# A change to a kernel

A Trainium2 kernel in Tile for eight cores. Each change is traced through the code before it is run; then its result is given, and at the end why.

## The inputs

From the reference program:

~~~python
kernel_name = 'mk_prb_d1_jaxref_r8_d7edf2'
_drawn_inputs = setup_float32
def setup_float32(seed: int=0):
    np.random.seed(seed)
    _w = jnp.asarray
    def _L0_attn_setup():
        import jax, jax.numpy as jnp
        import numpy as np
        B, S, E, H = (2, 256, 256, 16)
        D = E // H
        NEG = -1e+30
        def alibi_slopes(n_heads):
            return jnp.asarray(2.0 ** (-8.0 * np.arange(1, n_heads + 1) / n_heads), dtype=jnp.float32)
        key = jax.random.key(0)
        ks = jax.random.split(key, 5)
        sc = 0.02
        return {'x': jax.random.normal(ks[0], (B, S, E), dtype=jnp.float32), 'Wq': jax.random.normal(ks[1], (E, E), dtype=jnp.float32) * sc, 'Wk': jax.random.normal(ks[2], (E, E), dtype=jnp.float32) * sc, 'Wv': jax.random.normal(ks[3], (E, E), dtype=jnp.float32) * sc, 'Wo': jax.random.normal(ks[4], (E, E), dtype=jnp.float32) * sc, 'bo': jnp.zeros((E,), dtype=jnp.float32)}
    _L0_attn_in = _L0_attn_setup()
    def _L0_ffn_setup():
        import jax, jax.numpy as jnp
        import numpy as np
        TOP_K = 2
        key = jax.random.key(0)
        ks = jax.random.split(key, 4)
        G, S, F, E, H = (4, 256, 256, 8, 256)
        return {'x': jax.random.normal(ks[0], (G, S, F), dtype=jnp.float32), 'router_logits': jax.random.normal(ks[1], (F, E), dtype=jnp.float32) * 0.02, 'gating_einsum': jax.random.normal(ks[2], (E, 2, H, F), dtype=jnp.float32) * 0.02, 'linear': jax.random.normal(ks[3], (E, H, F), dtype=jnp.float32) * 0.02, 'per_expert_scale': jnp.ones((E,), dtype=jnp.float32), 'router_scale': jnp.ones((F,), dtype=jnp.float32)}
    _L0_ffn_in = _L0_ffn_setup()
    _d = {'L0_attn_x': _L0_attn_in['x'], 'L0_attn_Wq': _L0_attn_in['Wq'], 'L0_attn_Wk': _L0_attn_in['Wk'], 'L0_attn_Wv': _L0_attn_in['Wv'], 'L0_attn_Wo': _L0_attn_in['Wo'], 'L0_attn_bo': _L0_attn_in['bo'], 'L0_ffn_router_logits': _L0_ffn_in['router_logits'], 'L0_ffn_gating_einsum': _L0_ffn_in['gating_einsum'], 'L0_ffn_linear': _L0_ffn_in['linear'], 'L0_ffn_per_expert_scale': _L0_ffn_in['per_expert_scale'], 'L0_ffn_router_scale': _L0_ffn_in['router_scale']}
    _x0 = _d['L0_attn_x']
    _d['L0_attn_x'] = jax.random.normal(jax.random.fold_in(jax.random.key(0), 1), (4, 1024, 256), dtype=_x0.dtype)
    del _x0
    return _d
def setup_float32(seed=0):
    import zlib
    import numpy as np
    out = dict(_drawn_inputs(seed))
    spreads = {'L0_attn_bo': (0.0, 0.1),
     'L0_ffn_per_expert_scale': (1.0, 0.6),
     'L0_ffn_router_scale': (1.0, 0.6)}
    factors = {'L0_attn_Wq': 8.0,
     'L0_attn_Wk': 8.0,
     'L0_attn_Wv': 3.573,
     'L0_attn_Wo': 3.581,
     'L0_ffn_router_logits': 5.078,
     'L0_ffn_gating_einsum': 4.379,
     'L0_ffn_linear': 4.382}
    for name, (base, spread) in spreads.items():
        noise = np.random.default_rng([zlib.crc32(name.encode()), seed]).standard_normal(out[name].shape)
        drawn = base * np.exp(spread * noise) if base else spread * noise
        out[name] = jnp.asarray(drawn.astype(out[name].dtype))
    for name, factor in factors.items():
        out[name] = (out[name] * factor).astype(out[name].dtype)
    return out
def setup_inputs():
    return {k: jnp.asarray(v).astype(jnp.bfloat16) for k, v in setup_float32(0).items()}
~~~

## The kernel

This version passes the check below. Lines that stand in the diff are not repeated here, as marked.

~~~python
import numpy as np
import ml_dtypes
import concourse.bass as bass
from concourse import mybir
BF = mybir.dt.bfloat16
F32 = mybir.dt.float32
ACT = mybir.ActivationFunctionType
OP = mybir.AluOpType
AX = mybir.AxisListType
PE = mybir.EngineType.PE
ACTE = mybir.EngineType.Activation
NH = 16
NSTEEP = 4
LAST = 3
TOK = np.concatenate([np.arange(0, 128, 2), np.arange(1, 128, 2)])
def input_shard_spec():
    return {"L0_attn_x": (("core_a", "core_b"), None, None)}
def _alibi_factors():
    a = 2.0 ** (-8.0 * np.arange(1, NH + 1) / NH) / 4.0
    tok = (np.arange(8)[None, :] * 128 + TOK[:, None]).astype(np.float64)
    f = np.zeros((128, 8, 28), np.float32)
    for h in range(NSTEEP):
        for v in range(4):
            f[:, :, h * 4 + v] = np.exp(np.minimum(a[h] * (tok - (256 * v + 128)), 60.0))
    for h in range(NSTEEP, NH):
        f[:, :, 12 + h] = np.exp(a[h] * (tok - 512))
    return f
def _masks():
    m = np.zeros((2, 128, 64), np.float32)
    for par in range(2):
        m[par] = TOK[:, None] <= 2 * np.arange(64)[None, :] + par
    return np.concatenate([m, m], axis=2).astype(ml_dtypes.bfloat16)
def _relative():
    tok = (np.arange(8)[:, None] * 128 + TOK[None, :]).reshape(-1)
    r = tok[None, None, :] - 768.0 - 2 * np.arange(128)[None, :, None] - np.arange(2)[:, None, None]
    return np.where(r <= 0, r, -1e30).astype(np.float32)
def _slot(h, j):
    return h * 4 + j if h < NSTEEP else 12 + h
def kernel(tc, ins, outs):
# ... lines 40 to 46 stand in the diff
    i_dram = nc.inline_tensor(c16, name="ident_c")
# ... lines 48 to 55 stand in the diff
        def load_x(eng, c):
            eng.dma_start(out=xn_[:, 2 * c:2 * c + 2, :], in_=xv[:, c])
        load_x(nc.sync, 0)
        load_x(nc.scalar, 1)
        load_x(nc.scalar, 3)
        load_x(nc.sync, 2)
        eps_t = sb.tile([128, 3], F32, name="eps_t")
        nc.vector.memset(eps_t[:, 0:1], 1e-5)
        nc.vector.memset(eps_t[:, 1:2], 256e-11)
        nc.scalar.activation(eps_t[:, 2:3], eps_t[:, 0:1], ACT.Sqrt)
        zer = sb.tile([128, 512], BF, name="zer")
        nc.vector.memset(zer[:], 0.0)
        ones = sb.tile([128, 128], BF, name="ones")
        nc.vector.memset(ones[:], 1.0)
        c16t = sb.tile([128, 128], BF, name="c16t")
        nc.sync.dma_start(out=c16t[:], in_=i_dram[:, :])
        ident = c16t[:, 0:128]
        wk_ = sb.tile([128, 2, 256], BF, name="wkk")
        wq_ = sb.tile([128, 2, 256], BF, name="wqq")
        wv_ = sb.tile([128, 2, 256], BF, name="wvv")
        wo_ = sb.tile([128, 2, 256], BF, name="woo")
# ... lines 77 to 92 stand in the diff
        nc.gpsimd.dma_start(out=rs[:], in_=ins["L0_ffn_router_scale"].rearrange("(k p o) -> p k o", p=128, o=1))
        pes = sb.tile([128, 8], BF, name="pes")
        nc.gpsimd.dma_start(out=pes[:], in_=ins["L0_ffn_per_expert_scale"][:].partition_broadcast(128))
        xrT = sb.tile([128, 2, 1024], BF, name="xrT")
        for h in range(2):
            nc.sync.dma_start_transpose(out=xrT[:, :, 512 * h:512 * h + 512], in_=x[0, 512 * h:512 * h + 512, :])
        wg = sb.tile([128, 8, 2, 512], BF, name="wg")
        ge = ins["L0_ffn_gating_einsum"]
        def load_gates(e):
            nc.sync.dma_start_transpose(out=wg[:, e], in_=ge[e].rearrange("two h f -> (two h) f"))
        for e in range(6):
            load_gates(e)
        pwarm = psS.tile([128, 1024], F32, name="pwarm", tag="S")
        for i in range(11):
# ... lines 107 to 114 stand in the diff
            nc.vector.memset(b[:].rearrange("p (a c) -> p a c", c=256)[:, :, 0:64], 0.0)
        for b in PB[1]:
# ... lines 117 to 125 stand in the diff
        srt = sb.tile([128, 8], F32, name="srt")
        xnn = sb.tile([128, 8, 256], BF, name="xnn")
# ... lines 128 to 134 stand in the diff
            nc.vector.bn_stats(st6[:, a, :], xn_[:, a, :])
            nc.vector.bn_stats(st6[:, b, :], xn_[:, b, :])
            nc.vector.bn_aggr(mv[:, a, :], st6[:, a, :])
            nc.vector.bn_aggr(mv[:, b, :], st6[:, b, :])
            nc.scalar.activation(sd[:, a:b + 1], mv[:, a:b + 1, 1], ACT.Sqrt, bias=eps_t[:, 0:1])
            if c == 3:
                nc.scalar.activation(srt[:], mv[:, :, 1], ACT.Sqrt, scale=256.0 * (1 + 1e-6), bias=eps_t[:, 1:2])
        def lnorm(c):
            a, b = 2 * c, 2 * c + 1
            nc.vector.reciprocal(sd[:, a:b + 1], sd[:, a:b + 1])
            if c < 2:
                nc.vector.scalar_tensor_tensor(nmr[:, b:b + 1], mv[:, b, 0:1], -1.0, sd[:, b:b + 1], OP.mult, OP.mult)
                nc.scalar.activation(xnn[:, b, :], xn_[:, b, :], ACT.Identity, scale=sd[:, b:b + 1], bias=nmr[:, b:b + 1])
            else:
                nc.gpsimd.tensor_scalar(xnn[:, b, :], xn_[:, b, :], mv[:, b, 0:1], sd[:, b:b + 1], OP.subtract, OP.mult)
            nc.vector.tensor_scalar(xnn[:, a, :], xn_[:, a, :], mv[:, a, 0:1], sd[:, a:a + 1], OP.subtract, OP.mult)
        def trans(c):
            pt = psG.tile([128, 2, 256], BF, name="pt", tag="g")
            for t in range(2):
                for k in range(2):
                    nc.tensor.transpose(pt[:, k].rearrange("p (s t i) -> p t s i", t=2, i=64)[:, t], xnn[:, 2 * c + t, k * 128:k * 128 + 128], ident)
            nc.scalar.activation(xT[:, :, 256 * c:256 * c + 256], pt[:], ACT.Copy)
        def own(c):
            nc.vector.tensor_copy(
                xoT[:, :, 128 * c:128 * c + 128].rearrange("p k (t i) -> p k t i", i=64),
                xT[:, :, 256 * c:256 * c + 256].rearrange("p k (t i) -> p k t i", i=128)[:, :, :, bass.ds(par * 64, 64)])
        pks = {}
        def kq_mm(c):
            cs = slice(128 * c, 128 * c + 128)
            pk = pks[c] = psS.tile([128, 1024], F32, name="pk", tag="S")
            for g in range(2):
                for k in range(2):
                    nc.tensor.matmul(pk[:, g * 256:(g + 1) * 256], wk_[:, k, g * 128:(g + 1) * 128], xT[:, k, 256 * c:256 * c + 256], start=(k == 0), stop=(k == 1), skip_group_check=True)
            for g in range(2):
                for k in range(2):
                    nc.tensor.matmul(pk[:, 512 + g * 128:512 + (g + 1) * 128], wq_[:, k, g * 128:(g + 1) * 128], xoT[:, k, cs], start=(k == 0), stop=(k == 1), skip_group_check=True)
# ... lines 171 to 184 stand in the diff
                for k in range(2):
                    nc.tensor.matmul(pv[:, u, :], xT[:, k, t * 128:(t + 1) * 128], wv_[:, k], start=(k == 0), stop=(k == 1), skip_group_check=True)
            nc.vector.tensor_tensor(
                V[:, 2 * c:2 * c + 2, 16:28, 0:16], pv[:, :, 64:256].rearrange("p t (h d) -> p t h d", d=16),
                ff[:, 2 * c:2 * c + 2, 16:28].unsqueeze(3).broadcast_to((128, 2, 12, 16)), OP.mult)
            for u in range(2):
                t = 2 * c + u
                nc.vector.tensor_tensor(
                    V[:, t, 0:16, 0:16].rearrange("p (h v) d -> p h v d", v=4)[:, :, c:4],
                    pv[:, u, 0:64].rearrange("p (h d) -> p h d", d=16).unsqueeze(2).broadcast_to((128, 4, 4 - c, 16)),
                    ff[:, t, 0:16].rearrange("p (h v) -> p h v", v=4)[:, :, c:4].unsqueeze(3).broadcast_to((128, 4, 4 - c, 16)), OP.mult)
        wr2 = sb.tile([128, 2, 2, 8], BF, name="wr2")
        lg = sb.tile([128, 4, 8], F32, name="lg")
        mx = sb.tile([128, 4, 8], F32, name="mx")
        th = sb.tile([128, 4], F32, name="th")
        w_bf = sb.tile([128, 8, 4], BF, name="w_bf")
        def router_weights():
            rsf = sb.tile([128, 2], F32, name="rsf")
            nc.vector.tensor_copy(rsf[:], rs[:, :, 0])
# ... lines 204 to 210 stand in the diff
                if step == 0:
                    for k in range(2):
                        nc.tensor.matmul(pc[:], ones[:], wr2[:, k], start=(k == 0), stop=(k == 1))
                    cm = sb.tile([128, 8], F32, name="cm")
                    nc.vector.tensor_reduce(cm[:], pc[:].rearrange("p two e -> p e two"), AX.X, OP.add)
# ... lines 216 to 222 stand in the diff
            nc.vector.reciprocal(srt[:], srt[:])
            lga = sb.tile([128, 4, 16], F32, name="lga")
            nc.vector.tensor_reduce(lga[:].rearrange("p c (t e) -> p c t e", e=8), pl[:].rearrange("p c t two e -> p c t e two"), AX.X, OP.add)
            nc.vector.tensor_copy(lg[:], lga[:, :, bass.ds(par * 8, 8)])
            ix = sb.tile([128, 4, 8], mybir.dt.uint32, name="ix")
            for t in range(4):
                nc.vector.max(mx[:, t], lg[:, t])
                nc.vector.max_index(ix[:, t], mx[:, t], lg[:, t])
            nc.vector.tensor_tensor(th[:], mx[:, :, 0], mx[:, :, 1], OP.subtract)
            nc.vector.tensor_tensor(th[:], th[:], srt[:].rearrange("p (c two) -> p c two", two=2)[:, :, bass.ds(par, 1)].rearrange("p c o -> p (c o)"), OP.mult)
            ixf = sb.tile([128, 4, 2], F32, name="ixf")
            nc.vector.tensor_copy(ixf[:], ix[:, :, 0:2])
            oh = sb.tile([128, 2, 4, 8], F32, name="oh")
            for s in range(2):
                nc.vector.tensor_tensor(oh[:, s], ixf[:, :, s].unsqueeze(2).broadcast_to((128, 4, 8)), iota8.unsqueeze(1).broadcast_to((128, 4, 8)), OP.is_equal)
            nc.vector.tensor_tensor(df[:, 0], oh[:, 0], oh[:, 1], OP.add)
            nc.vector.tensor_tensor(df[:, 1], oh[:, 0], oh[:, 1], OP.subtract)
        def router_tanh():
            nc.scalar.activation(th[:], th[:], ACT.Tanh, scale=0.5)
            nc.vector.tensor_tensor(df[:, 1], df[:, 1], th[:].unsqueeze(2).broadcast_to((128, 4, 8)), OP.mult)
            nc.vector.tensor_tensor(df[:, 0], df[:, 0], df[:, 1], OP.add)
# ... lines 244 to 250 stand in the diff
            nc.sync.dma_start(out=w_scr[:, :].rearrange("e (c n) -> (e c) n", n=128), in_=wT[:])
        def wb_load():
            for q in range(2):
                nc.sync.dma_start(out=wb[:, 4 * q:4 * q + 4], in_=w_scr[4 * q:4 * q + 4, :].partition_broadcast(128))
        gg = sb.tile([128, 16, 512], BF, name="gg")
        hh = sb.tile([128, 16, 512], BF, name="hh")
        def gate_half(u, half, direct=False):
            e, m = u // 2, u % 2
            c0 = 256 * half + 128 * m
            pg = psG.tile([128, 512], F32, name="pg", tag="g")
            for k in range(2):
                nc.tensor.matmul(pg[:], wg[:, e, k, c0:c0 + 128], xoT[:, k], start=(k == 0), stop=(k == 1))
            if half:
                nc.vector.tensor_tensor(hh[:, u], pg[:], wb[:, e], OP.mult)
                if direct:
                    nc.vector.tensor_tensor(hh[:, u], hh[:, u], gg[:, u], OP.mult)
            elif direct:
# ... lines 268 to 297 stand in the diff
            count[kind] += 1
            w = (256, 512, 768, 1024)[j]
            nh = len(heads)
            Pv = P[:, 0:nh * w].rearrange("p (a b) -> p a b", b=w)
            Sv = ps[:, 0:nh * w].rearrange("p (a b) -> p a b", b=w)
            nc.scalar.activation(Pv[:, :, 64:w], Sv[:, :, 64:w], ACT.Exp, scale=0.25)
            eng.tensor_tensor(Pv[:, :, 64:192], Pv[:, :, 64:192], msk[:].unsqueeze(1).broadcast_to((128, nh, 128)), OP.mult)
            return P
        st = {}
        def start_acc(j):
            pc = psC.tile([128, 16, 18], F32, name="pc", tag="c")
            nc.tensor.matmul(pc[:].rearrange("p h d -> p (h d)"), zer[:, 0:128], zer[:, 0:288], start=True, stop=False, skip_group_check=True)
            st[j] = pc
        def pv_tile(j, heads, P):
            if j not in st:
                start_acc(j)
            w = (256, 512, 768, 1024)[j]
            for i, h in enumerate(heads):
                for t in range(2 * j + 2):
                    o = i * w + (256 + 128 * t if t < 2 * j else 128 if t == 2 * j else 0)
                    nc.tensor.matmul(st[j][:, h, :], P[:, o:o + 128], V[:, t, _slot(h, j), :], start=False, stop=(t == 2 * j + 1), skip_group_check=True)
        def norm(j):
            pc = st[j]
            rc = wk.tile([128, 16], F32, name="rc")
            nc.vector.reciprocal(rc[:], pc[:, :, 16])
            cn = wk.tile([128, 16, 16], BF, name="cn", bufs=4)
            nc.vector.tensor_tensor(cn[:], pc[:, :, 0:16], rc[:].unsqueeze(2).broadcast_to((128, 16, 16)), OP.mult)
            nc.vector.tensor_copy(lall[:, j], pc[:, :, 16:18])
            return cn
        def check(j):
            ok = wk.tile([128, 3, 16], F32, name="ok")
            nc.vector.tensor_scalar(ok[:, 0], lall[:, j, :, 0], 1e-25, None, OP.is_ge)
            nc.vector.tensor_scalar(ok[:, 1], lall[:, j, :, 0], 1e30, None, OP.is_le)
            nc.vector.scalar_tensor_tensor(ok[:, 2], lall[:, j, :, 0], 1e30, lall[:, j, :, 1], OP.mult, OP.is_ge)
            nc.vector.tensor_reduce(good[:, j:j + 1], ok[:], AX.XY, OP.min)
# ... lines 333 to 347 stand in the diff
            for k in range(2):
                nc.tensor.matmul(po[:], cTs[j][:, k], wo_[:, k], start=False, stop=(k == 1), skip_group_check=True)
            nc.vector.tensor_tensor(fin[j][:, 0:256], po[:], xb[:, j], OP.add)
            cc.remote_dma_broadcast_einops(every[j][:], fin[j][:], remote_sem=cc.sems[j], repeat="R p f -> S p R f")
        def store(j, cc):
            cc.wait_inc(cc.sems[j], 16, acquire=[every[j][:]])
            nc.sync.dma_start(out=outv[j], in_=every[j][:].rearrange("p (b two) f -> p b (two f)", two=2))
# ... lines 355 to 392 stand in the diff
            nc.sync.dma_start(out=lin[:], in_=ins["L0_ffn_linear"].rearrange("e (k p) f -> p e k f", p=128))
# ... lines 394 to 410 stand in the diff
                    for k in range(2):
                        nc.tensor.matmul(pgs[half], wg[:, e, k, c0:c0 + 128], xoT[:, k], start=(k == 0), stop=(k == 1))
                nc.scalar.activation(gg[:, u], pgs[0], ACT.Gelu_apprx_tanh)
                nc.vector.tensor_tensor(hh[:, u], pgs[1], wb[:, e], OP.mult)
                nc.vector.tensor_tensor(hh[:, u], hh[:, u], gg[:, u], OP.mult)
# ... lines 416 to 422 stand in the diff
        trans(0)
        own(0)
        kq_mm(0)
# ... lines 426 to 485 stand in the diff
            cc.remote_dma_broadcast_einops(flags[:], mine[:], remote_sem=cc.sems[4], repeat="R p f -> S p R f")
            finish(3, cc)
            for j in range(4):
# ... lines 489 to 495 stand in the diff
        flagi = sb.tile([1, 1], mybir.dt.int32, name="flagi")
        nc.vector.tensor_copy(flagi[:], flag[:])
        fv = nc.values_load(flagi[0:1, 0:1], min_val=0, max_val=1024)
        with tc.If(fv < 1024):
            rel = sb.tile([128, 1024], F32, name="rel")
            nc.sync.dma_start(out=rel[:], in_=rel_dram[bass.ds(par, 1)].rearrange("o p j -> (o p) j"))
            Vf = sb.tile([128, 8, 16, 18], BF, name="Vf")
            nc.gpsimd.memset(Vf[:], 1.0)
            for t in range(8):
                pv = psG.tile([128, 256], F32, name="pvf", tag="g")
                for k in range(2):
                    nc.tensor.matmul(pv[:], xT[:, k, t * 128:(t + 1) * 128], wv_[:, k], start=(k == 0), stop=(k == 1))
                nc.vector.tensor_copy(Vf[:, t, :, 0:16], pv[:].rearrange("p (h d) -> p h d", d=16))
            with tc.collective(replica_groups=[list(range(8))], shared_outs=[e_[:] for e_ in every], sems=4) as cc:
                for j in range(4):
# ... lines 511 to 521 stand in the diff
                        nc.vector.tensor_reduce(mxr[:, 0:1], sc[:, 0:n], AX.X, OP.max)
                        nc.vector.tensor_scalar(mxr[:, 1:2], mxr[:, 0:1], -0.25, None, OP.mult)
                        Pq = wk.tile([128, 1024], BF, name="Pq")
                        nc.scalar.activation(Pq[:, 0:n], sc[:, 0:n], ACT.Exp, scale=0.25, bias=mxr[:, 1:2])
                        ptq = psG.tile([128, 1024], BF, name="ptq", tag="g")
                        for t in range(n // 128):
                            nc.tensor.transpose(ptq[:, t * 128:t * 128 + 128], Pq[:, t * 128:t * 128 + 128], ident)
                        Pk = wk.tile([128, 1024], BF, name="Pk")
                        nc.vector.tensor_copy(Pk[:, 0:n], ptq[:, 0:n])
                        for t in range(n // 128):
                            nc.tensor.matmul(st[j][:, h, :], Pk[:, t * 128:t * 128 + 128], Vf[:, t, h, :], start=False, stop=(t == n // 128 - 1), skip_group_check=True)
                    norms[j] = norm(j)
                    for q in range(4):
                        down(j, q)
                    ctx_t(j)
                    finish(j, cc, again=True)
                for j in range(4):
                    store(j, cc)
~~~

## The check

Each version is built for the chip and then run in the instruction-level simulator with its race detector on. The run must end, and the outputs must be finite and agree with the reference within bounds. A version can fail by a data race, a semaphore race, a deadlock, NaN or inf, wrong values, a read of memory that it has not written, or a refusal by the build. The simulator fills memory that was never written with NaN and refuses most reads of bytes that still belong to an earlier tile. Tile gives a tile its slot at its first write; tiles of one tag take their slots in the order in which the code first writes them, while other ready work may be reordered; a deadlock over slots is found when the kernel is built.

## Change 1, to the kernel above

~~~diff
--- before.py
+++ after.py
@@ -40,7 +40,8 @@
     nc = tc.nc
     out = outs[0]
     x = ins["L0_attn_x"]
-    c32 = np.concatenate([_alibi_factors().reshape(128, 224), np.tile(np.arange(8.0), (128, 1))], axis=1)
+    rm = np.stack([(np.arange(128) % 32) < 16, (np.arange(128) % 32) >= 16], axis=1).astype(np.float32)
+    c32 = np.concatenate([_alibi_factors().reshape(128, 224), np.tile(np.arange(8.0), (128, 1)), rm], axis=1)
     c32_dram = nc.inline_tensor(np.ascontiguousarray(c32, dtype=np.float32), name="consts32")
     m_dram = nc.inline_tensor(_masks(), name="causal_m")
     c16 = np.eye(128).astype(ml_dtypes.bfloat16)
@@ -48,8 +49,8 @@
     rel_dram = nc.inline_tensor(_relative(), name="alibi_rel")
     w_scr = nc.dram_tensor("w_scr", (8, 512), BF)
     with tc.sbuf_pool(name="sb", bufs=1) as sb, tc.sbuf_pool(name="work", bufs=2) as wk, \
-            tc.psum_pool(name="psS", bufs=2) as psS, tc.psum_pool(name="psG", bufs=2) as psG, \
-            tc.psum_pool(name="psC", bufs=1) as psC, tc.psum_pool(name="psO", bufs=1) as psO:
+            tc.psum_pool(name="psS", bufs=3) as psS, tc.psum_pool(name="psG", bufs=1) as psG, \
+            tc.psum_pool(name="psC", bufs=1) as psC:
         DVE = mybir.EngineType.DVE
         xn_ = sb.tile([128, 8, 256], BF, name="xnat")
         xv = x[0].rearrange("(c p two) e -> p c two e", p=128, two=2)
@@ -77,16 +78,13 @@
         for t_, n in ((wq_, "L0_attn_Wq"), (wk_, "L0_attn_Wk"), (wv_, "L0_attn_Wv")):
             nc.scalar.dma_start(out=t_[:], in_=ins[n].rearrange("(k p) d -> p k d", p=128))
         par = nc.partition_id(engines=[mybir.EngineType.SP, DVE]) % 2
-        c32t = sb.tile([128, 232], F32, name="c32t")
+        c32t = sb.tile([128, 234], F32, name="c32t")
         nc.sync.dma_start(out=c32t[:], in_=c32_dram[:, :])
         ff = c32t[:, 0:224].rearrange("p (t s) -> p t s", t=8)
         iota8 = c32t[:, 224:232]
+        rmask = c32t[:, 232:234]
         msk = sb.tile([128, 128], BF, name="msk")
         nc.sync.dma_start(out=msk[:], in_=m_dram[bass.ds(par, 1)].rearrange("o p j -> (o p) j"))
-        hm = sb.tile([128, 8, 128], BF, name="hm")
-        nc.gpsimd.memset(hm[:], 1.0)
-        nc.gpsimd.affine_select(hm[:], hm[:], [[-16, 8], [0, 128]], OP.is_ge, 0.0, base=0, channel_multiplier=1)
-        nc.gpsimd.affine_select(hm[:], hm[:], [[16, 8], [0, 128]], OP.is_ge, 0.0, base=15, channel_multiplier=-1)
         wr = sb.tile([128, 2, 8], BF, name="wr")
         nc.gpsimd.dma_start(out=wr[:], in_=ins["L0_ffn_router_logits"].rearrange("(k p) e -> p k e", p=128))
         rs = sb.tile([128, 2, 1], BF, name="rs")
@@ -107,8 +105,7 @@
             nc.tensor.matmul(pwarm[:, 0:512], zer[:, 0:128], zer[:], start=True, stop=True)
         PB = {0: [sb.tile([128, 1024], BF, name=f"P0_{i}") for i in range(4)],
               1: [sb.tile([128, 1024], BF, name=f"P1_{i}") for i in range(4)],
-              2: [sb.tile([128, 1024], BF, name=f"P2_{i}") for i in range(5)]}
-        QZ = sb.tile([128, 2, 8, 512], BF, name="QZ")
+              2: [sb.tile([128, 1024], BF, name=f"P2_{i}") for i in range(6)]}
         V = sb.tile([128, 8, 28, 18], BF, name="V")
         nc.vector.memset(V[:, :, :, 17], 1.0)
         for b in PB[0]:
@@ -117,9 +114,6 @@
             nc.vector.memset(b[:].rearrange("p (a c) -> p a c", c=512)[:, :, 0:64], 0.0)
         for b in PB[2]:
             nc.vector.memset(b[:, 0:64], 0.0)
-        nc.vector.memset(QZ[:, 0, :, 256:512], 0.0)
-        for q in range(4):
-            nc.gpsimd.memset(QZ[:, 1, 2 * q:2 * q + 2, 256:512], 0.0)
         st6 = sb.tile([128, 8, 6], F32, name="st6")
         mv = sb.tile([128, 8, 2], F32, name="mv")
         sd = sb.tile([128, 8], F32, name="sd")
@@ -128,7 +122,9 @@
         xT = sb.tile([128, 2, 1024], BF, name="xT")
         xoT = sb.tile([128, 2, 512], BF, name="xoT")
         KT = sb.tile([128, 2, 1024], BF, name="KT")
-        QT = sb.tile([128, 2, 512], BF, name="QT")
+        KR = sb.tile([128, 2, 1024], BF, name="KR")
+        QT = sb.tile([128, 2, 2, 512], BF, name="QT")
+        QR = sb.tile([128, 2, 2, 512], BF, name="QR")
         nmr = sb.tile([128, 8], F32, name="nmr")
         def stats(c):
             a, b = 2 * c, 2 * c + 1
@@ -171,14 +167,12 @@
         def kq_out(c):
             cs = slice(128 * c, 128 * c + 128)
             pk = pks[c]
-            nc.scalar.activation(QT[:, :, cs], pk[:, 512:768].rearrange("p (g n) -> p g n", g=2), ACT.Copy)
+            nc.vector.tensor_tensor(
+                QT[:, :, :, cs], pk[:, 512:768].rearrange("p (g n) -> p g n", g=2).unsqueeze(2).broadcast_to((128, 2, 2, 128)),
+                rmask.unsqueeze(1).unsqueeze(3).broadcast_to((128, 2, 2, 128)), OP.mult)
             nc.scalar.activation(KT[:, :, 256 * c:256 * c + 256], pk[:, 0:512].rearrange("p (g n) -> p g n", g=2), ACT.Copy)
-        def qmask(c):
-            cs = slice(128 * c, 128 * c + 128)
-            for g in range(2):
-                nc.vector.tensor_tensor(QZ[:, g, :, cs], QT[:, g, cs].unsqueeze(1).broadcast_to((128, 8, 128)), hm[:], OP.mult)
         def vals(c):
-            pool, tag = ((psC, "c"), (psO, "o"), (psG, "g"), (psG, "g"))[c]
+            pool, tag = ((psC, "c"), (psC, "c"), (psG, "g"), (psG, "g"))[c]
             pv = pool.tile([128, 2, 256], F32, name="pv", tag=tag)
             for u in range(2):
                 t = 2 * c + u
@@ -204,7 +198,7 @@
             wrf = sb.tile([128, 2, 8], F32, name="wrf")
             for k in range(2):
                 nc.vector.tensor_scalar(wrf[:, k], wr[:, k], rsf[:, k:k + 1], None, OP.mult)
-            pc = psO.tile([128, 2, 8], F32, name="pcs", tag="o")
+            pc = psG.tile([128, 2, 8], F32, name="pcs", tag="g")
             for step in range(2):
                 nc.vector.tensor_copy(wr2[:, :, 0], wrf[:])
                 nc.vector.tensor_tensor(wr2[:, :, 1], wrf[:], wr2[:, :, 0], OP.subtract)
@@ -216,7 +210,7 @@
                     nc.vector.scalar_tensor_tensor(wrf[:], cm[:].unsqueeze(1).broadcast_to((128, 2, 8)), -1.0 / 256, wrf[:], OP.mult, OP.add)
         df = sb.tile([128, 2, 4, 8], F32, name="df")
         def router():
-            pl = psO.tile([128, 4, 2, 2, 8], F32, name="pl", tag="o")
+            pl = psG.tile([128, 4, 2, 2, 8], F32, name="pl", tag="g")
             for t in range(8):
                 for k in range(2):
                     nc.tensor.matmul(pl[:, t // 2, t % 2], xrT[:, k, 256 * (t // 2) + t % 2:256 * (t // 2) + 256:2], wr2[:, k], start=(k == 0), stop=(k == 1), skip_group_check=True)
@@ -244,7 +238,7 @@
             nc.vector.scalar_tensor_tensor(w_bf[:].rearrange("p e c -> p c e"), df[:, 0], 0.5, pes[:].unsqueeze(1).broadcast_to((128, 4, 8)), OP.mult, OP.mult)
         wb = sb.tile([128, 8, 512], BF, name="wb")
         def weights_out():
-            pw = psO.tile([32, 128], BF, name="pw", tag="o")
+            pw = psG.tile([32, 128], BF, name="pw", tag="g")
             nc.tensor.transpose(pw[:], w_bf[:].rearrange("p e c -> p (e c)"), ident)
             wT = sb.tile([32, 128], BF, name="wT")
             nc.vector.tensor_copy(wT[:], pw[:])
@@ -268,30 +262,43 @@
                 nc.scalar.activation(gg[:, u], pg[:], ACT.Gelu_apprx_tanh)
             else:
                 nc.vector.tensor_copy(gg[:, u], pg[:])
-        def gelu_batch(a, b):
+        def gelu_batch(a, b, eng):
             nc.scalar.activation(gg[:, a:b], gg[:, a:b], ACT.Gelu_apprx_tanh)
-            nc.vector.tensor_tensor(hh[:, a:b], hh[:, a:b], gg[:, a:b], OP.mult)
+            eng.tensor_tensor(hh[:, a:b], hh[:, a:b], gg[:, a:b], OP.mult)
         lall = sb.tile([128, 4, 16, 2], F32, name="lall")
         good = sb.tile([128, 4], F32, name="good")
         every = [sb.tile([128, 8, 256], BF, name=f"every{j}") for j in range(4)]
         fin = [sb.tile([128, 256], BF, name=f"fin{j}") for j in range(4)]
         outv = out.rearrange("b (j p two) f -> j p b (two f)", p=128, two=2)
         count = {0: 0, 1: 0, 2: 0}
-        def s_mm(j, heads):
-            ps = psS.tile([128, 1024], F32, name="ps", tag="S")
+        def s_pair(j, pair):
             w = (256, 512, 768, 1024)[j]
-            for i, h in enumerate(heads):
-                g, h8 = h // 8, h % 8
-                b = i * w
-                for t in [2 * j + 1, 2 * j] + list(range(2 * j)):
-                    o, q0 = b + 256 + 128 * t, 128 * j
-                    if t == 2 * j:
-                        o = b + 128
-                    elif t > 2 * j:
-                        o, q0 = b + 64, 128 * j + 64
-                    n = 128 * (j + 1) - q0
-                    nc.tensor.matmul(ps[:, o:o + n], KT[:, g, t * 128:(t + 1) * 128], QZ[:, g, h8, q0:q0 + n], start=True, stop=True, skip_group_check=True)
-            return ps
+            tiles_, streams = [], []
+            for heads in pair:
+                ps = psS.tile([128, 1024], F32, name="ps", tag="S")
+                tiles_.append(ps)
+                banks = ([], [])
+                for i, h in enumerate(heads):
+                    b = i * w
+                    for t in [2 * j + 1, 2 * j] + list(range(2 * j)):
+                        o, q0 = b + 256 + 128 * t, 128 * j
+                        if t == 2 * j:
+                            o = b + 128
+                        elif t > 2 * j:
+                            o, q0 = b + 64, 128 * j + 64
+                        banks[o // 512].append((ps, h, t, o, q0))
+                streams += banks
+            for i in range(max(map(len, streams))):
+                for q in streams:
+                    for ps, h, t, o, q0 in q[i:i + 1]:
+                        n = 128 * (j + 1) - q0
+                        g, qd, hp = h // 8, (h % 8) // 2, h % 2
+                        kk, qq = KT, QT
+                        if j >= 2 and o >= 512:
+                            kk, qq, qd = KR, QR, (qd + 2) % 4
+                        r = slice(32 * qd, 32 * qd + 32)
+                        nc.tensor.matmul(ps[:, o:o + n], kk[r, g, t * 128:(t + 1) * 128], qq[r, g, hp, q0:q0 + n], start=True, stop=True, skip_group_check=True)
+            return tiles_
         def s_exp(j, heads, ps, eng):
             kind = min(j, 2)
             P = PB[kind][count[kind] % len(PB[kind])]
@@ -333,15 +340,15 @@
         pos = {}
         def down(j, q):
             if q == 0:
-                pos[j] = psO.tile([128, 256], F32, name="po", tag="o")
+                pos[j] = psG.tile([128, 256], F32, name="po", tag="g")
             for u in range(4 * q, 4 * q + 4):
                 nc.tensor.matmul(pos[j][:], hh[:, u, j * 128:(j + 1) * 128], lin[:, u // 2, u % 2], start=(u == 0), stop=False, skip_group_check=True)
         cTs = {}
         def ctx_t(j):
-            pt = psG.tile([128, 2, 128], BF, name="ptc", tag="g")
+            pt = psC.tile([128, 2, 128], BF, name="ptc", tag="c")
             for k in range(2):
                 nc.tensor.transpose(pt[:, k], norms[j][:, 8 * k:8 * k + 8].rearrange("p h d -> p (h d)"), ident)
-            cTs[j] = wk.tile([128, 2, 128], BF, name="cT")
+            cTs[j] = wk.tile([128, 2, 128], BF, name="cT", bufs=4)
             nc.vector.tensor_copy(cTs[j][:], pt[:])
         def finish(j, cc, again=False):
             po = pos[j]
@@ -355,38 +362,45 @@
         flags = sb.tile([128, 8, 2], BF, name="flags")
         mine = sb.tile([128, 2], BF, name="mine")
         nc.vector.memset(mine[:], 1.0)
-        tiles = [(0, [4 * i + q for q in range(4)]) for i in range(4)]
-        tiles += [(1, [2 * i, 2 * i + 1]) for i in range(8)]
-        tiles += [(2, [h]) for h in range(16)] + [(3, [h]) for h in range(16)]
+        pairs = [(0, [[8 * g + 4 * i + q for q in range(4)] for i in range(2)]) for g in range(2)]
+        pairs += [(1, [[8 * g + hp + 4 * i, 8 * g + hp + 4 * i + 2] for i in range(2)]) for g in range(2) for hp in range(2)]
+        for j in (2, 3):
+            pairs += [(j, [[8 * g + 4 * i + hp], [8 * g + 4 * i + hp + 2]]) for g in range(2) for i in range(2) for hp in range(2)]
         lin = sb.tile([128, 8, 2, 256], BF, name="lin")
         xo = sb.tile([128, 4, 256], BF, name="xown")
         bo_b = sb.tile([128, 256], BF, name="bo_b")
         xb = sb.tile([128, 4, 256], F32, name="xb")
         xov = x[0].rearrange("(j p two) e -> two p j e", two=2, p=128)
         pend, norms = [], {}
-        def do_pv():
-            n, P = pend.pop(0)
-            j, heads = tiles[n]
-            pv_tile(j, heads, P)
-            if n + 1 == len(tiles) or tiles[n + 1][0] != j:
-                norms[j] = norm(j)
-                if j != LAST:
-                    check(j)
+        def pv_one(i):
+            n, Ps = pend[0]
+            j, pair = pairs[n]
+            pv_tile(j, pair[i], Ps[i])
+            if i == 1:
+                pend.pop(0)
+                if n + 1 == len(pairs) or pairs[n + 1][0] != j:
+                    norms[j] = norm(j)
+                    if j != LAST:
+                        check(j)
         after = {}
-        def at(n, f, *a):
-            after.setdefault(n, []).append(lambda: f(*a))
-        def tile_s(n, before_exp=None):
-            j, heads = tiles[n]
-            ps = s_mm(j, heads)
-            if before_exp:
-                before_exp()
-            pend.append((n, s_exp(j, heads, ps, nc.vector if n >= len(tiles) - 2 else nc.gpsimd)))
-        def tile_step(n, before_exp=None):
-            tile_s(n, before_exp)
-            if len(pend) > 2:
-                do_pv()
-            for f in after.get(n, []):
+        def at(n, half, f, *a):
+            after.setdefault((n, half), []).append(lambda: f(*a))
+        def run(n, half):
+            for f in after.get((n, half), []):
                 f()
+        def pair_s(n):
+            j, pair = pairs[n]
+            eng = nc.vector if n == len(pairs) - 1 else nc.gpsimd
+            pend.append((n, [s_exp(j, heads, ps, eng) for heads, ps in zip(pair, s_pair(j, pair))]))
+        def pair_step(n):
+            run(n, 0)
+            pair_s(n)
+            ready = len(pend) > 1
+            if ready:
+                pv_one(0)
+            run(n, 1)
+            if ready:
+                pv_one(1)
         def late_loads():
             for e in range(6, 8):
                 load_gates(e)
@@ -394,17 +408,17 @@
             nc.sync.dma_start(out=wo_[:], in_=ins["L0_attn_Wo"].rearrange("(k p) d -> p k d", p=128))
             nc.sync.dma_start(out=xo[:], in_=xov[bass.ds(par, 1)].rearrange("o p j e -> (o p) j e"))
             nc.sync.dma_start(out=bo_b[:], in_=ins["L0_attn_bo"][:].partition_broadcast(128))
-        def q_spread(h):
-            nc.sync.dma_start(out=QZ[16 * h:16 * h + 16, :, h, 256:512], in_=QT[16 * h:16 * h + 16, :, 256:512])
+        def roll():
+            nc.sync.dma_start(out=KR[0:64], in_=KT[64:128])
+            nc.sync.dma_start(out=KR[64:128], in_=KT[0:64])
+            nc.sync.dma_start(out=QR[0:64, :, :, 256:512], in_=QT[64:128, :, :, 256:512])
+            nc.sync.dma_start(out=QR[64:128, :, :, 256:512], in_=QT[0:64, :, :, 256:512])
         NA = 8
         def mid():
             def direct(i):
                 u = NA + i
-                if i % 2 == 0:
-                    big = psS.tile([128, 1024], F32, name="pgs", tag="S")
-                    pgs = [big[:, 0:512], big[:, 512:1024]]
-                else:
-                    pgs = [psG.tile([128, 512], F32, name="pg", tag="g")[:] for _ in range(2)]
+                big = psS.tile([128, 1024], F32, name="pgs", tag="S")
+                pgs = [big[:, 0:512], big[:, 512:1024]]
                 e, m = u // 2, u % 2
                 for half in range(2):
                     c0 = 256 * half + 128 * m
@@ -416,7 +430,7 @@
             for i in range(8):
                 direct(i)
                 if i % 2 == 1:
-                    gelu_batch(i - 1, i + 1)
+                    gelu_batch(i - 1, i + 1, nc.vector if i == 7 else nc.gpsimd)
         for c in range(4):
             stats(c)
             lnorm(c)
@@ -426,60 +440,58 @@
         kq_out(0)
         trans(1)
         own(1)
-        qmask(0)
         kq_mm(1)
         kq_out(1)
-        tile_s(0)
+        pair_s(0)
         trans(2)
         own(2)
         trans(3)
         own(3)
-        qmask(1)
-        tile_s(1)
         vals(0)
         nc.vector.tensor_copy(V[:, :, :, 16], ff)
         kq_mm(2)
         kq_out(2)
-        tile_s(2)
+        pair_s(1)
         kq_mm(3)
         kq_out(3)
         router_weights()
         router()
         router_tanh()
-        tile_s(3)
-        for _ in range(4):
-            do_pv()
         vals(1)
+        for i in range(4):
+            pv_one(i % 2)
         weights_out()
-        for h in range(8):
-            q_spread(h)
+        roll()
         wb_load()
         late_loads()
         vals(2)
         vals(3)
         manual = tc.manual_schedule()
         manual.__enter__()
-        for n in range(4, 6):
-            tile_step(n)
-        halves = [(u, 0) for u in range(NA)] + [(u, 1) for u in range(NA)]
-        for i, uh in enumerate(halves):
-            at(6 + i, gate_half, *uh)
+        halves = [(u, h) for h in range(2) for u in range(NA)]
+        slots = [(n, 1) for n in range(2, 6)]
+        for n in range(6, 14):
+            slots += [(n, 0), (n, 1)] if n % 2 == 0 else [(n, 1)]
+        for (n, half), uh in zip(slots, halves):
+            at(n, half, gate_half, *uh)
         for j in range(4):
-            at(12 + j, lambda j=j: nc.gpsimd.tensor_tensor(xb[:, j], xo[:, j], bo_b[:], OP.add))
-        for n in range(6, 28):
-            tile_step(n)
+            at(8 + j, 1, lambda j=j: nc.gpsimd.tensor_tensor(xb[:, j], xo[:, j], bo_b[:], OP.add))
+        at(2, 0, ctx_t, 0)
+        at(7, 0, ctx_t, 1)
+        at(15, 0, ctx_t, 2)
+        for n in range(2, 14):
+            pair_step(n)
         with tc.collective(replica_groups=[list(range(8))], shared_outs=[e_[:] for e_ in every] + [flags[:]], sems=5) as cc:
             for j in range(4):
                 for q in range(4):
-                    at(28 + 4 * j + q - (j == 3), down, j, q)
+                    at(14 + 2 * j + q // 2, q % 2, down, j, q)
                 if j < 3:
-                    at(28 + 4 * j, ctx_t, j)
-                    at(28 + 4 * j + 3, finish, j, cc)
+                    at(14 + 2 * j + 1, 1, finish, j, cc)
             mid()
-            for n in range(28, 44):
-                tile_step(n)
-            while pend:
-                do_pv()
+            for n in range(14, 22):
+                pair_step(n)
+            pv_one(0)
+            pv_one(1)
             ctx_t(3)
             check(3)
             nc.vector.tensor_reduce(mine[:, 0:1], good[:], AX.X, OP.min)
@@ -489,7 +501,7 @@
                 store(j, cc)
             cc.wait_inc(cc.sems[4], 16, acquire=[flags[:]])
         manual.__exit__(None, None, None)
-        pf = psO.tile([1, 8], F32, name="pf", tag="o")
+        pf = psG.tile([1, 8], F32, name="pf", tag="g")
         nc.tensor.matmul(pf[:], ones[:, 0:1], flags[:, :, 0], start=True, stop=True)
         flag = sb.tile([1, 1], F32, name="flag")
         nc.vector.tensor_reduce(flag[:], pf[:], AX.X, OP.add)
@@ -511,11 +523,12 @@
                     start_acc(j)
                     n = 256 * (j + 1)
                     for h in range(16):
-                        g, h8 = h // 8, h % 8
+                        g, hp = h // 8, h % 2
+                        r = slice(16 * (h % 8 - hp), 16 * (h % 8 - hp) + 32)
                         ps = psS.tile([128, 1024], F32, name="psf", tag="S")
                         for c in range(0, n, 512):
                             m = min(512, n - c)
-                            nc.tensor.matmul(ps[:, c:c + m], QZ[:, g, h8, 128 * j:128 * j + 128], KT[:, g, c:c + m], start=True, stop=True)
+                            nc.tensor.matmul(ps[:, c:c + m], QT[r, g, hp, 128 * j:128 * j + 128], KT[r, g, c:c + m], start=True, stop=True)
                         sc = wk.tile([128, 1024], F32, name="sc")
                         nc.vector.scalar_tensor_tensor(sc[:, 0:n], rel[:, 768 - 256 * j:1024], float(2.0 ** (-(h + 1) / 2)), ps[:, 0:n], OP.mult, OP.add)
                         mxr = wk.tile([128, 2], F32, name="mxr")
~~~

### Trace

1. The hunks in order.
   - `c32` gains two columns `rm`.
   - Pools: `psS` 2 to 3 buffers, `psG` 2 to 1, `psO` removed.
   - `c32t` widens to 234 and `rmask` is new; `hm` is removed.
   - `PB[2]` has 6 buffers; `QZ` and its memsets are removed.
   - `KR` and `QR` are new; `QT` gains a parity dimension.
   - `kq_out` masks on Vector; `qmask` is gone; `vals(1)` moves to tag "c".
   - `pcs`, `pl`, `pw`, `po` and `pf` move to tag "g"; `ptc` moves to "c"; `cT` has 4 buffers.
   - `gelu_batch` takes an engine.
   - `s_mm` becomes `s_pair`, using 32-row matmuls.
   - The tile list becomes `pairs`, with `pv_one`, `at(n, half, ...)` and `pair_step`.
   - `roll` replaces `q_spread`; `mid` uses only "S".
   - The prologue and schedule are rewritten; the fallback reads `QT`/`KT` in 32-row slices.

2. PSUM and SBUF space. An "S" tile is 1024 fp32, two banks, so three take 6. "g" is one bank (widest: `pv` 2x256 fp32, `pg` 512 fp32 and `ptq` 1024 bf16, each 2 KiB). "c" is one bank, `pv` again 2 KiB. The total is 8 of 8. SBUF loses `QZ` (16 KiB) and `hm` (2 KiB), and gains one P (2 KiB), `KR` (4), `QR` (4), `QT` (+2) and two `cT` (1 KiB). It shrinks.

3. Does masked Q select the right head? Head h owns rows 16*(h%8) of group g. With qd=(h%8)//2 and hp=h%2 that is 32*qd+16*hp. `rm` column 0 is true for p%32<16 and column 1 for the rest, so `QT[r, g, hp]` over `slice(32*qd, 32*qd+32)` holds the head and zeros for its neighbour. The K slice has the same 32 rows. For h=5, qd=2 and hp=1: rows 64..95, live 80..95. This matches.

4. Is the new `tensor_tensor` legal? Output, `pk` view and `rmask` view all come to (128,2,2,128): partition plus three dims. One input is in PSUM, the other in SBUF, and the output is bf16 in SBUF. Vector reads `pk[:, 512:768]` (bank 1 of the tile) while ScalarE reads `pk[:, 0:512]` (bank 0), so the banks differ. The trips c=0..3 fill all 512 columns of `QT`. `rmask` bytes arrive with the `c32t` DMA.

5. Can two row tiles write one PSUM bank? The Trainium skill's PSUM page says that different row tiles may not write one bank at the same time, and that it's up to software to ensure synchronization between them. Each stream is one bank, so its row group must be constant.
   - j=0, pair 0: tile heads 0..3, w=256. Bank 0 has heads 0,1 (qd 0) and bank 1 has heads 2,3 (qd 1). The second tile, heads 4..7, gives qd 2 and 3.
   - j=1, g=0, hp=0: heads [0,2] and [4,6], w=512, one head per bank: qd 0,1,2,3.
   - j=2, first pair: heads 0 and 2. Bank 0 uses qd 0 and 1. For `o >= 512` the rolled operands give qd 2 and 3. With i=1 bank 0 has 2,3 and bank 1 has 0,1.
   - j=3, last pair: heads 13 and 15, qd 2,3 in bank 0 and 0,1 in bank 1.
   Every bank has one row group, and the four concurrent streams have four. A later tile in the slot waits for the exp that read the earlier one. Closed.

6. Bank crossing and coverage. Offsets are b+64 (n=64), b+128 (n=128), then 256+128t (n=128); j=2 gives 64,128,256,384 in bank 0 and 512,640 in bank 1, and j=3 reaches 896+128=1024. None crosses 512. Exp reads from 64 to w, all written. P columns 0:64 of every head are zeroed in all buffers; the `PB[2]` loop now covers six.

7. Who writes `KR` and `QR` before the first read? `roll` swaps halves: `KR[0:64]=KT[64:128]` and the reverse, so quadrant qd sits at (qd+2)%4, as `s_pair` indexes. It is issued after `kq_out(3)`, so Tile's tracking makes it wait for all of `KT`. `QR` gets only columns 256:512; readers have j>=2, q0>=256. Its unwritten columns 0:256 are not read. The first reader is pair 6, well after `roll`.

8. Operand starts. K slices start at 0, 32, 64 or 96 on both operands, and the output at partition 0. The Trainium skill's TensorE page lists row tiles at exactly those starts, with the row taken from the operands. Each has 32 rows and 128 stationary columns.

9. Does the single "c" slot cycle? Order: `vals(0)`, `vals(1)`, `pc` for j=0 through four `pv_one` calls (pairs 0,1), `norm(0)`. `ctx_t(0)` runs at (2,0); step 2 has one pending pair, so no PV. Step 3 starts `pc` 1 with pair 2. Pair 5 is consumed in step 6, giving `norm(1)`; `ctx_t(1)` at (7,0) precedes step 7's first PV for j=2. Pair 13 ends in step 14; `ctx_t(2)` at (15,0) precedes pair 14's PV. Pair 21 ends after the loop, then `ctx_t(3)`. Each occupant's last reader is written before the next first write.

10. Does the single "g" slot cycle? Prologue uses are sequential. Slots for `gate_half` count 4 for n=2..5, then 3 per even/odd pair over 6..13, 12: 16 for 16 halves, all before n=14. `down(j,0)` is at (14+2j,0) and `down(j,3)` at (15+2j,1), registered ahead of `finish(j)` there. `down(j+1,0)` comes at (16+2j,0), after `po` was read. `direct` in `mid` takes only "S". `finish(3)` precedes `pf`. In the fallback `ptq`, then `po` through `finish`, then the next j. No overlap.

11. "S" and P slots. A pair holds two "S" tiles of three, first written in order tile 0, tile 1; exps need only their matmuls and a free P. At most two pairs of P are live: 4 buffers for kinds 0 and 1, 6 for kind 2. No cycle.

12. Remaining data. `gelu_batch` covers units 0..7 at i=1,3,5,7; GpSimd touches only SBUF. `cTs[0]` from step 2 lives to `finish(0)` at (15,1); four buffers and four `cn` hold it. Fallback r = 16*(h%8-hp) is 32*qd, with two banks of one row group per tile. Names `QZ`, `hm`, `psO`, `tiles` and `do_pv` have no reader left.

13. Weighing. The riskiest new access is concurrent 32-row matmuls into shared "S" tiles; `banks[o // 512]` with the rolled `KR`/`QR` gives each bank one row group. The single-slot "c" and "g" orders come next, and both close by trip count. Residual doubt lies in how the builder takes row starts of 96. The forecast is a pass.

Verdict before the run: it passes the check (chance of passing: 83 in 100).

### Result

The version passed the check.

## Why change 1 passed

A near version deadlocked:

~~~text
concourse.bass_interp.DeadlockException: Deadlock detected!
Tile cT_1143 (needed by I-1144, InstTensorCopy from kernel.py::352) is waiting for a slot of tag 'cT' (without tag= or offset=, a tile's tag is its name) of pool 'work' (bufs=2); all of that tag's slots are held by cT_543, cT_754.
Tile pc_1171 (needed by I-1172, InstMatmult from kernel.py::316) is waiting for a slot of tag 'c' of pool 'psC' (bufs=1); all of that tag's slots are held by ptc_1140.
If the tiles on a line above must be live at the same time, raise bufs= for their tag or give some of them another tag.
[cut]
~~~

From that version to this one:

~~~diff
--- before.py
+++ after.py
@@ -349,5 +349,5 @@
             for k in range(2):
                 nc.tensor.transpose(pt[:, k], norms[j][:, 8 * k:8 * k + 8].rearrange("p h d -> p (h d)"), ident)
-            cTs[j] = wk.tile([128, 2, 128], BF, name="cT")
+            cTs[j] = wk.tile([128, 2, 128], BF, name="cT", bufs=4)
             nc.vector.tensor_copy(cTs[j][:], pt[:])
         def finish(j, cc, again=False):
~~~

The tightest place is the early `ctx_t`: it runs at (2,0), (7,0) and (15,0) for j=0, 1, 2, while `finish(0, cc)`, the only reader of `cTs[0]`, comes at (15,1). At (15,0) three `cT` tiles are therefore live, and `cTs[1]` is held until (17,1). The line `name="cT", bufs=4` gives each j its own slot.

The near version left that tag with the pool's two buffers, and its message says so: a `cT` tile waits while `cT_543` and `cT_754` hold both slots. These are likely `cTs[0]` and `cTs[1]`, with the waiting copy in `ctx_t(2)`.

Without that copy `ptc_1140` is not read out and keeps the only "c" slot, so the next `pc`, likely `start_acc(3)` inside `pv_one(0)` of step 15, waits too. `finish(0, cc)`, which would free a `cT`, is written after it under `manual_schedule`, and the cycle closes. The rule, from the message and the code, is that a tag needs as many slots as tiles live together: three here.

The other risk, two row tiles in one bank, is closed by `banks[o // 512]` with `KR`/`QR`: one row group per bank. The PSUM page supplies that rule. The near version built no program, so nothing reached a chip.

The trace in hindsight. The forecast was right. Step 12 decided it: "`cTs[0]` from step 2 lives to `finish(0)` at (15,1); four buffers" names the lifetime and the line the near run shows to be needed. Step 9 places `ctx_t(2)` ahead of the j=3 accumulator, the other half of the cycle, without counting the three live `cT` tiles. Steps 5 and 9 to 11 recount correctly. The build's acceptance settles step 13's doubt about row starts of 96 for the builder; the chip is not run.

To carry over. When a producer such as `ctx_t` is moved earlier while its consumer `finish` stays late, count the tiles of its output tag live at once against `bufs`, and follow what the blocked copy holds, here the single "c" slot.
